# A change to a kernel

A Trainium2 kernel in raw Bass. Each change is traced through the code before it is run; then its result is given, and at the end why.

## The inputs

From the reference program:

~~~python
kernel_name = 'mk_seq_postln_d1_jaxref_r8_d81b5e'
_drawn_inputs = setup_inputs
def setup_inputs(seed: int=0):
    np.random.seed(seed)
    _w = jnp.asarray
    def _L0_attn_setup():
        import jax, jax.numpy as jnp
        import numpy as np
        D_MODEL = 128
        D_STATE = 128
        BATCH = 8
        SEQ = 512
        key = jax.random.key(seed)
        ks = jax.random.split(key, 10)
        s = 0.1
        return {'x': jax.random.normal(ks[0], (BATCH, SEQ, D_MODEL), dtype=jnp.float32), 'Wi': jax.random.normal(ks[1], (D_STATE, D_MODEL), dtype=jnp.float32) * 0.02, 'bi': jnp.zeros((D_STATE,), dtype=jnp.float32), 'Ws': jax.random.normal(ks[2], (D_STATE, D_MODEL), dtype=jnp.float32) * 0.02, 'bs': jnp.zeros((D_STATE,), dtype=jnp.float32), 'Wo': jax.random.normal(ks[3], (D_MODEL, D_STATE), dtype=jnp.float32) * 0.02, 'bo': jnp.zeros((D_MODEL,), dtype=jnp.float32), 'A': jax.random.normal(ks[4], (D_STATE, D_STATE), dtype=jnp.float32) * s, 'B': jax.random.normal(ks[5], (D_STATE, D_STATE), dtype=jnp.float32) * s, 'C': jax.random.normal(ks[6], (D_STATE, D_STATE), dtype=jnp.float32) * s}
    _L0_attn_in = _L0_attn_setup()
    def _L0_ffn_setup():
        import jax, jax.numpy as jnp
        import numpy as np
        DIM = 128
        HIDDEN = 384
        SCALE = 1.0 / 127.0
        def _dequant(w_int, dtype):
            return w_int.astype(dtype) * jnp.asarray(SCALE, dtype)
        key = jax.random.key(seed)
        k_x, k_g, k_u, k_d = jax.random.split(key, 4)
        x = jax.random.normal(k_x, (4, 256, DIM), dtype=jnp.float32)
        w_gate = jax.random.randint(k_g, (HIDDEN, DIM), -127, 128, dtype=jnp.int32)
        w_up = jax.random.randint(k_u, (HIDDEN, DIM), -127, 128, dtype=jnp.int32)
        w_down = jax.random.randint(k_d, (DIM, HIDDEN), -127, 128, dtype=jnp.int32)
        return {'x': x, 'w_gate': w_gate, 'w_up': w_up, 'w_down': w_down}
    _L0_ffn_in = _L0_ffn_setup()
    _d = {'L0_attn_x': _L0_attn_in['x'], 'L0_attn_Wi': _L0_attn_in['Wi'], 'L0_attn_bi': _L0_attn_in['bi'], 'L0_attn_Ws': _L0_attn_in['Ws'], 'L0_attn_bs': _L0_attn_in['bs'], 'L0_attn_Wo': _L0_attn_in['Wo'], 'L0_attn_bo': _L0_attn_in['bo'], 'L0_attn_A': _L0_attn_in['A'], 'L0_attn_B': _L0_attn_in['B'], 'L0_attn_C': _L0_attn_in['C'], 'L0_ffn_w_gate': _L0_ffn_in['w_gate'], 'L0_ffn_w_up': _L0_ffn_in['w_up'], 'L0_ffn_w_down': _L0_ffn_in['w_down']}
    _x0 = _d['L0_attn_x']
    _d['L0_attn_x'] = jax.random.normal(jax.random.fold_in(jax.random.key(seed), 1), (8, 512, 128), dtype=_x0.dtype)
    del _x0
    return _d
def setup_inputs(seed=0):
    import zlib
    import numpy as np
    out = dict(_drawn_inputs(seed))
    spreads = {'L0_attn_bi': (0.0, 0.1), 'L0_attn_bs': (0.0, 0.1), 'L0_attn_bo': (0.0, 0.1)}
    factors = {}
    for name, (base, spread) in spreads.items():
        noise = np.random.default_rng([zlib.crc32(name.encode()), seed]).standard_normal(out[name].shape)
        drawn = base * np.exp(spread * noise) if base else spread * noise
        out[name] = jnp.asarray(drawn.astype(out[name].dtype))
    for name, factor in factors.items():
        out[name] = (out[name] * factor).astype(out[name].dtype)
    return out
~~~

## The kernel

This version passes the check below. Parts that the changes do not touch are left out, as marked.

~~~python
import concourse.bass as bass
from concourse import mybir
from contextlib import ExitStack
BATCH, SEQ, D, HIDDEN = 8, 512, 128, 384
STEPS = 16
BLK = STEPS * BATCH
NBLK = SEQ // STEPS
HT = HIDDEN // D
EPS = 1e-5
SCALE = 1.0 / 127.0
RSQRT_MAGIC = 0x5F3759DF - 0x40000000 - 0x00400000
NEWTON = 3
# ... lines 13 to 21 stand in the diff
def post_ln_recurrent_block(nc, x_t, w_chain, w_out, bo_row, w_gate_up, w_down, out):
# ... lines 23 to 28 stand in the diff
            return ctx.enter_context(nc.sbuf_tensor(name, shape, dt))
        def bank(name):
            return ctx.enter_context(nc.psum_tensor(name, [128, 512], fp32))
        def sem(name):
            return ctx.enter_context(nc.semaphore(name))
        x_sb = sb("x_sb", [D, SEQ * BATCH])
        wc = sb("wc", [D, 4 * D + 2])
        A_T, B_T, Wi, Ws = (wc[:, i * D:(i + 1) * D] for i in range(4))
        bs_col, bi_col = wc[:, 4 * D:4 * D + 1], wc[:, 4 * D + 1:4 * D + 2]
        wo = sb("wo", [D, 2 * D])
        C, Wo_T = wo[:, 0:D], wo[:, D:2 * D]
        bo_sb = sb("bo_sb", [1, D])
        wgu_int = sb("wgu_int", [D, 2 * HIDDEN], int32)
        wd_int = sb("wd_int", [D, HT * D], int32)
        wgu = sb("wgu", [D, 2 * HIDDEN])
        wd = sb("wd", [D, HT * D])
        prev_x_T = sb("prev_x_T", [D, 2 * D])
        AWs_T, BWi_T = prev_x_T[:, 0:D], prev_x_T[:, D:2 * D]
        WoC_T = sb("WoC_T", [D, D])
        mix_x_T = sb("mix_x_T", [D, D])
# ... lines 49 to 55 stand in the diff
        ident = sb("ident", [128, 128])
        x_blk = sb("x_blk", [D, 2, BATCH + BLK])
        h = sb("h", [D, 2, BLK])
        x1 = sb("x1", [BLK, 2, D])
        x1_T = sb("x1_T", [D, BLK])
        th = sb("th", [D, HT, BLK])
        gt = sb("gt", [D, HT, BLK])
        hid = sb("hid", [D, HT, BLK])
        y = sb("y", [BLK, 2, D])
        stats = sb("stats", [BLK, 2, 6])
# ... lines 66 to 77 stand in the diff
        warm_ps = bank("warm_ps")
        def mix(parity):
            return mix_bank[parity][:, 0:D]
        def x1T(parity):
            return mix_bank[parity][:, D:D + BLK]
        def z(k, i, parity):
            at = i * BATCH
            if isinstance(k, int) and k == 0 and i == 0:
                return mix_bank[0][:, 0:BATCH]
# ... lines 87 to 101 stand in the diff
        z_ready = sem("z_ready")
        h_ready = sem("h_ready")
        mix_ready = sem("mix_ready")
        x1_ready = sem("x1_ready")
        x1T_ready, x1T_copied = sem("x1T_ready"), sem("x1T_copied")
        gate_ready, up_ready = sem("gate_ready"), sem("up_ready")
        th_ready = sem("th_ready")
        hid_ready = sem("hid_ready")
        down_ready = sem("down_ready")
        y_ready = sem("y_ready")
# ... lines 112 to 118 stand in the diff
        def _(sp):
            sp.dma_start(wc[:, D:2 * D], w_chain[:, D:2 * D]).then_inc(bwi_loaded, 16)
            sp.dma_start(wc[:, 0:D], w_chain[:, 0:D]).then_inc(aws_loaded, 16)
            sp.wait_ge(bwi_loaded, 32)
# ... lines 123 to 125 left out
            sp.dma_start(wo[:], w_out[:, :]).then_inc(wo_loaded, 16)
            sp.dma_start(bo_sb[:], bo_row[:, :]).then_inc(wo_loaded, 16)
# ... lines 128 to 130 left out
            sp.dma_start(wd_int[:], w_down[:, :]).then_inc(ffn_loaded, 16)
# ... lines 132 to 136 left out
            def store(k, parity):
                sp.wait_ge(y_ready, k + 2)
                sp.dma_start(out[bass.ds(k * BLK, BLK), :], y[:, parity, :]).then_inc(y_stored[parity], 16)
# ... lines 140 to 148 left out
            store(LAST - 1, 0)
            store(LAST, 1)
            for parity in range(2):
                sp.wait_ge(y_stored[parity], 16 * (NBLK // 2))
        @block.gpsimd
        def _(pool):
            nc.gpsimd.memset(ones[:], 1.0).then_inc(consts_ready, 1)
            pool.wait_ge(consts_ready, 1)
            nc.gpsimd.affine_select(out=ident[:], in_=ones[:], compare_op=ALU.is_equal, fill=0.0,
                                    base=0, pattern=[[-1, 128]],
                                    channel_multiplier=1).then_inc(consts_ready, 1)
            nc.gpsimd.affine_select(out=row0[:], in_=ones[:], compare_op=ALU.is_equal, fill=0.0,
# ... lines 161 to 171 stand in the diff
                    pool.wait_ge(x_blk_used, k - 1)
                if first and parity == 0:
                    nc.gpsimd.tensor_copy(x_blk[:, parity, BATCH:BATCH + BLK],
# ... lines 175 to 180 left out
            copy_x(0, 0, first=True)
            pool.wait_ge(x_loaded[1], 16)
            copy_x(1, 1, first=True)
# ... lines 184 to 188 left out
                copy_x(j * 2, 0)
                copy_x(j * 2 + 1, 1)
            pool.wait_ge(x_loaded[4], 16)
# ... lines 192 to 201 stand in the diff
            act.dma_start(wc[:, 2 * D:3 * D], w_chain[:, 2 * D:3 * D]).then_inc(bwi_loaded, 16)
            act.dma_start(wc[:, 3 * D:4 * D + 2], w_chain[:, 3 * D:4 * D + 2]).then_inc(aws_loaded, 16)
            act.dma_start(x_sb[:, a:b], x_t[:, a:b]).then_inc(x_loaded[0], 16)
            nc.scalar.preload_act_table(TANH)
            def chain_tanh(k, i, parity):
                act.wait_ge(z_ready, k * STEPS + i + 1)
                nc.scalar.activation(h[:, parity, i * BATCH:(i + 1) * BATCH],
                                     z(k, i, parity), TANH).then_inc(h_ready, 1)
            def gate_tanh(k, j):
                act.wait_ge(gate_ready, k + 1)
                nc.scalar.activation(th[:, j, :], gate_ps[:, j * BLK:(j + 1) * BLK], TANH,
                                     scale=0.5).then_inc(th_ready, 1)
            def period(k, parity, ffn=True):
                for i in range(STEPS):
                    chain_tanh(k, i, parity)
                    if ffn and 10 <= i < 10 + HT:
                        gate_tanh(k - 1, i - 10)
            period(0, 0, ffn=False)
            period(1, 1)
            with nc.scalar.Fori(1, NBLK // 2 - 1) as j:
# ... lines 222 to 234 stand in the diff
                for c in range(0, D, COLS):
                    last = nc.tensor.matmul(out[c:c + COLS, :], lhsT[:, c:c + COLS], rhs,
                                            start=start, stop=stop, skip_group_check=True)
                return last
            def chain_step(k, i, parity):
                at = i * BATCH
                rhs = h[:, parity, at - BATCH:at] if i else h[:, 1 - parity, BLK - BATCH:BLK]
                pe.wait_ge(h_ready, k * STEPS + i)
                mm(z(k, i, parity), A_T, rhs, start=False,
                   stop=True).then_inc(z_ready, 1)
            def pre_x(k, parity):
                pe.wait_ge(x_blk_ready, k + 1)
                mm(pre[parity][:, 0:BLK], BWi_T, x_blk[:, parity, BATCH:BATCH + BLK],
                   start=True, stop=False)
            def pre_prev_x(parity):
                mm(pre[parity][:, 0:BLK], AWs_T, x_blk[:, parity, 0:BLK], start=False, stop=False)
            def pre_bias(parity):
# ... lines 252 to 264 stand in the diff
            def mix_h(parity):
                mm(mix(parity), h[:, parity, :], WoC_T[:], start=False,
                   stop=True).then_inc(mix_ready, 1)
            def turn_x1(k, parity):
                pe.wait_ge(x1_ready, k + 1)
                mm(x1T(parity), x1[:, parity, :], ident[:], start=True,
                   stop=True).then_inc(x1T_ready, 1)
            def gate(k, j):
                pe.wait_ge(x1T_copied, k + 1)
                last = mm(gate_ps[:, j * BLK:(j + 1) * BLK], wgu[:, j * D:(j + 1) * D], x1_T[:],
                          start=True, stop=True)
                if j == HT - 1:
                    last.then_inc(gate_ready, 1)
            def up(j):
                last = mm(up_ps[:, j * BLK:(j + 1) * BLK], wgu[:, HIDDEN + j * D:HIDDEN + (j + 1) * D],
                          x1_T[:], start=True, stop=True)
                if j == HT - 1:
                    last.then_inc(up_ready, 1)
            def residual(k):
                pe.wait_ge(y_ready, k + 1)
# ... lines 285 to 290 stand in the diff
                    last.then_inc(down_ready, 1)
            def period(k, parity, down_job=True):
                for i in range(STEPS):
                    chain_step(k, i, parity)
                    if not down_job and 1 <= i < 5:
                        keep_warm(WARM)
                    if i == 0:
                        mix_h(1 - parity)
                    if i == 1 and down_job:
                        residual(k - 2)
                    if 2 <= i < 2 + HT and down_job:
                        down(k - 2, i - 2)
                    if i == 5:
                        pre_x(k + 1, 1 - parity)
                    if i == 6:
                        turn_x1(k - 1, 1 - parity)
                    if i == 7:
# ... lines 308 to 314 stand in the diff
                        gate(k - 1, 2)
                    if 10 <= i < 10 + HT:
                        up(i - 10)
                    if i == 13:
                        pre_bias(1 - parity)
                    if i == 14:
                        mix_bias(parity)
                    if i == 15:
                        mix_x(parity)
            for columns in (496, 496, 496, 496, 496, 288):
                keep_warm(columns)
            pe.wait_ge(bwi_loaded, 32)
            mm(gate_ps[:, 0:D], Wi, B_T, start=True, stop=True).then_inc(products, 1)
            pe.wait_ge(aws_loaded, 32)
            mm(up_ps[:, 0:D], Ws, A_T, start=True, stop=True).then_inc(products, 1)
            mm(z(0, 0, 0), B_T, bi_head[:, 0:BATCH], start=True, stop=False)
            pe.wait_ge(folded, 1)
            pe.wait_ge(x_loaded[0], 16)
            mm(z(0, 0, 0), BWi_T, x_sb[:, 0:BATCH], start=False, stop=True).then_inc(z_ready, 1)
# ... lines 334 to 336 left out
            pe.wait_ge(folded, 2)
            mm(pre[1][:, BATCH:HEAD], AWs_T, x_sb[:, 0:HEAD - BATCH], start=False, stop=True)
            for i in range(1, STEPS):
# ... lines 340 to 342 left out
                if i == 1:
                    mm(pre[0][:, HEAD:BLK], BWi_T, x_sb[:, HEAD:BLK], start=True, stop=False)
                    mm(down_ps[:, 0:1], A_T, bs_col, start=True, stop=False)
                    mm(down_ps[:, 0:1], B_T, bi_col, start=False, stop=True).then_inc(products, 1)
                if i == 2:
                    mm(pre[0][:, HEAD:BLK], AWs_T, x_sb[:, HEAD - BATCH:BLK - BATCH], start=False,
                       stop=False)
                if i == 4:
                    pe.wait_ge(folded, 3)
                    mm(pre[0][:, HEAD:BLK], ident[:], z_wide[:, HEAD:BLK], start=False, stop=True)
                if i == 5:
                    pre_x(1, 1)
                if i == 6:
                    pre_prev_x(1)
# ... lines 357 to 363 stand in the diff
                    mm(up_ps[:, 0:D], Ws, WoC_T[:], start=True, stop=True).then_inc(products, 1)
                if i == 12:
                    nc.tensor.matmul(down_ps[0:1, 0:D], bs_col, WoC_T[:], start=True, stop=True,
                                     skip_group_check=True).then_inc(products, 1)
                if i == 14:
                    pe.wait_ge(folded, 6)
                    mix_bias(0)
                if i == 15:
                    mix_x(0)
            period(1, 1, down_job=False)
            period(2, 0)
# ... lines 375 to 383 stand in the diff
                    mix_h(0)
                if i == 1:
                    residual(LAST - 2)
# ... lines 387 to 453 stand in the diff
        def _(dve):
            class Counter:
                at = 0
            def signal(ins):
                Counter.at = Counter.at + 1
                ins.then_inc(dve_step, 1)
                return Counter.at
# ... lines 461 to 466 left out
            def ln_moments(n, before):
                dve.wait_ge(dve_step, before)
# ... lines 469 to 471 left out
            def ln_half(n, before):
                mean, var, nh, r, t = scratch(n)
                dve.wait_ge(dve_step, before)
                return signal(nc.vector.tensor_scalar(nh, var, EPS, -0.5, ALU.add, ALU.mult))
            def ln_guess(n, before):
                mean, var, nh, r, t = scratch(n)
                dve.wait_ge(dve_step, before)
                return signal(nc.vector.tensor_scalar(r.bitcast(int32), nh.bitcast(int32), -0.5,
                                                      float(RSQRT_MAGIC), ALU.mult, ALU.add))
            def ln_first(n, before):
                mean, var, nh, r, t = scratch(n)
                dve.wait_ge(dve_step, before)
# ... lines 484 to 486 left out
            def ln_square(n, before):
                mean, var, nh, r, t = scratch(n)
                dve.wait_ge(dve_step, before)
                return signal(nc.vector.tensor_tensor(t, rs[:, n, 2:3], r, ALU.mult))
            def ln_improve_pair(n, before):
                mean, var, nh, r, t = scratch(n)
                dve.wait_ge(dve_step, before)
# ... lines 494 to 496 left out
            def ln_improve(n, before):
                mean, var, nh, r, t = scratch(n)
                dve.wait_ge(dve_step, before)
                return signal(nc.vector.scalar_tensor_tensor(out=r, in0=t, scalar=1.5, in1=r,
                                                             op0=ALU.add, op1=ALU.mult))
            def ln_out(dst, v, n, before, done):
                mean, var, nh, r, t = scratch(n)
                dve.wait_ge(dve_step, before)
                nc.vector.tensor_scalar(dst, v, mean, r, ALU.subtract, ALU.mult).then_inc(done, 1)
            def ln_root(n, at):
                at = ln_first(n, ln_guess(n, ln_half(n, ln_moments(n, at))))
                at = ln_improve_pair(n, at)
                at = ln_improve_pair(n, ln_square(n, at))
# ... lines 510 to 512 left out
            def norm1(k, parity):
                dve.wait_ge(mix_ready, k + 1)
                v = mix(parity)
                ln_out(x1[:, parity, :], v, 0, ln_root(0, ln_stats(v, 0)), x1_ready)
            def copy_x1T(k, parity):
                dve.wait_ge(x1T_ready, k + 1)
                nc.vector.tensor_copy(x1_T[:], x1T(parity)).then_inc(x1T_copied, 1)
            def tiles(ps):
                return ps[:, 0:HT * BLK].rearrange("p (j n) -> p j n", j=HT)
            def gated_tiles(k):
                dve.wait_ge(th_ready, HT * (k + 1))
                return signal(nc.vector.scalar_tensor_tensor(
                    out=gt[:], in0=th[:], scalar=1.0, in1=tiles(gate_ps), op0=ALU.add, op1=ALU.mult))
            def hidden_tiles(k, gated):
                dve.wait_ge(dve_step, gated)
                dve.wait_ge(up_ready, k + 1)
                nc.vector.tensor_tensor(hid[:], gt[:], tiles(up_ps), ALU.mult).then_inc(hid_ready, 1)
            def hidden(k):
                hidden_tiles(k, gated_tiles(k))
            def norm2(k, parity, stored=None, down_ps=down_ps):
                dve.wait_ge(down_ready, k + 1)
                v = down_ps[:, 0:D]
                root = ln_root(1, ln_stats(v, 1))
                if stored is not None:
                    dve.wait_ge(y_stored[parity], stored * 16)
                ln_out(y[:, parity, :], v, 1, root, y_ready)
            dve.wait_ge(products, 1)
            nc.vector.tensor_copy(BWi_T, gate_ps[:, 0:D]).then_inc(folded, 1)
            dve.wait_ge(products, 2)
            nc.vector.tensor_copy(AWs_T, up_ps[:, 0:D]).then_inc(folded, 1)
            dve.wait_ge(products, 3)
            z_copied = signal(nc.vector.tensor_copy(z_col[:], down_ps[:, 0:1]))
            dve.wait_ge(consts_ready, 9)
# ... lines 546 to 563 stand in the diff
            norm2(0, 0)
            hidden(1)
            norm1(2, 0)
            copy_x1T(2, 0)
            norm2(1, 1)
            hidden(2)
            ahead = Counter.at
            per_period = 2 * LN_OPS + 1
            def period(k, parity, stored):
                norm1(k - 1, 1 - parity)
                copy_x1T(k - 1, 1 - parity)
                norm2(k - 2, parity, stored)
                hidden(k - 1)
            with nc.vector.Fori(2, NBLK // 2 - 1) as j:
                Counter.at = (j - 2) * (2 * per_period) + ahead
                period(j * 2, 0, j - 1)
                period(j * 2 + 1, 1, j - 1)
# ... lines 581 to 652 stand in the diff
    import concourse.bacc as bacc
    from concourse.bass_utils import run_bass_kernel_spmd
    cat = np.concatenate
    arrays = {
# ... lines 657 to 662 left out
        "w_down": np.transpose(np.reshape(np.transpose(L0_ffn_w_down), (HT, D, D)), (1, 0, 2)).reshape(D, HT * D),
# ... lines 664 to 666 left out
    ins = [nc.dram_tensor(n, a.shape, mybir.dt.from_np(a.dtype), kind="ExternalInput").ap()
# ... lines 668 to 671 left out
    rows = r.results[0]["out"]
    return np.ascontiguousarray(np.transpose(np.reshape(rows, (SEQ, BATCH, D)), (1, 0, 2)))
~~~

## The check

Each version is built for the chip and then run in the instruction-level simulator with its race detector on. The run must end, and the outputs must be finite and agree with the reference within bounds. A version can fail by a data race, a semaphore race, a deadlock, NaN or inf, wrong values, a read of memory that it has not written, or a refusal by the build. The simulator fills memory that was never written with NaN and refuses most reads of bytes that still belong to an earlier tile. The race detector takes semaphore waits and drains, with what follows from them, as order. Queue order serves between TensorE's matmuls and transposes, except in the row-tile case below; on another engine it does not order a compute instruction's write after an earlier compute instruction's read, whatever the distance. It also counts as data races, when nothing orders them, two engines on one PSUM bank and 32-partition quadrant, reads included; two matmuls from different row tiles of one tiling mode into one bank and quadrant; and two Pool instructions in which different Q7 cores both read or both write the same 16 partitions, the cores being counted from each operand's start partition. A wait on an engine's compute instruction covers its earlier compute instructions. Most reads of SBUF or PSUM bytes last written under another tensor's name are refused, padding included.

## Change 1, to the kernel above

~~~diff
--- before.py
+++ after.py
@@ -13,9 +13,10 @@
 X_EARLY = 8
 X_CHUNKS = [(0, BLK), (BLK, 2 * BLK), (2 * BLK, 4 * BLK), (4 * BLK, X_EARLY * BLK),
             (X_EARLY * BLK, SEQ * BATCH)]
-EARLY = 96
+EARLY = 72
 LATE = BLK - EARLY
-TAIL_WARM = 3
+TAIL_WARM = 4
+EPS_COLUMN = (D * EPS) ** 0.5
 WARM = 512
 COLS = 32
 HEAD = 40
@@ -23,6 +24,8 @@
     fp32, int32 = mybir.dt.float32, mybir.dt.int32
     ALU = mybir.AluOpType
     TANH = mybir.ActivationFunctionType.Tanh
+    SQUARE = mybir.ActivationFunctionType.Square
+    COPY = mybir.ActivationFunctionType.Copy
     ctx = ExitStack()
     with ctx:
         def sb(name, shape, dt=fp32):
@@ -49,7 +52,7 @@
         z_col = sb("z_col", [D, 1])
         z_wide = sb("z_wide", [D, BLK])
         bi_head, bs_head = (c.to_broadcast([D, HEAD - BATCH]) for c in (bi_col, bs_col))
-        out_bias = sb("out_bias", [D, D])
+        out_bias = sb("out_bias", [D, D + 1])
         warm = nc.const_aps.tensor(1.0, [128, 512], mybir.dt.bfloat16)
         ones = sb("ones", [128, BLK])
         row0 = sb("row0", [128, BLK])
@@ -66,12 +69,21 @@
         mv = sb("mv", [BLK, 2, 2])
         rs = sb("rs", [BLK, 2, 4])
         minus_half = sb("minus_half", [BLK, 1])
-        stats_eps = sb("stats_eps", [BLK, 4, 9])
-        mean_var = sb("mean_var", [BLK, 4, 2])
-        root = sb("root", [BLK, 4])
-        less_mean = sb("less_mean", [BLK, 2, D])
-        centred = sb("centred", [BLK, 2, D])
-        diag = sb("diag", [BLK, BLK])
+        stats_eps = sb("stats_eps", [BLK, 3, 9])
+        mean_var = sb("mean_var", [BLK, 3, 2])
+        square_sum = sb("square_sum", [BLK, 3, 1])
+        squares = sb("squares", [BLK, D + 1])
+        root = sb("root", [BLK, 6])
+        mean_stats = sb("mean_stats", [D, 2, 6])
+        mean_of = sb("mean_of", [D, 2, 2])
+        wd_mean = sb("wd_mean", [D, HT])
+        sum_T = sb("sum_T", [D, BLK])
+        raw = sb("raw", [D, 2 * HT, LATE])
+        scaled = sb("scaled", [D, 2 * HT, LATE])
+        th_late = sb("th_late", [D, HT, LATE])
+        gate_up = sb("gate_up", [D, HT, LATE])
+        gt_early = sb("gt_early", [D, HT, EARLY])
+        hid_last = sb("hid_last", [D, HT, BLK])
         pre = [bank("pre_even"), bank("pre_odd")]
         mix_bank = [bank("mix_even"), bank("mix_odd")]
         gate_ps, up_ps, down_ps = (bank(n) for n in ("gate_ps", "up_ps", "down_ps"))
@@ -87,15 +99,18 @@
             if isinstance(k, int) and k == 0 and at < HEAD:
                 return pre[1][:, at:at + BATCH]
             return pre[parity][:, at:at + BATCH]
-        late_mix = pre[0][EARLY:BLK, 0:D]
-        late_x1T = pre[0][:, D:D + LATE]
-        late_gate, late_up = pre[1], mix_bank[0]
+        last_sum_T = pre[0][:, 0:BLK]
+        late_sum = mix_bank[0][0:LATE, 0:D + 1]
+        early_roots = mix_bank[1][:, D:D + EARLY]
+        late_roots = mix_bank[1][:, 2 * D:2 * D + LATE]
+        late_raw = pre[1][:, 0:2 * HT * LATE]
         last_down = warm_ps
         bwi_loaded, aws_loaded, wo_loaded, ffn_loaded = sem("bwi_loaded"), sem("aws_loaded"), sem("wo_loaded"), sem("ffn_loaded")
         x_loaded = [sem(f"x_loaded{i}") for i in range(len(X_CHUNKS))]
         consts_ready = sem("consts_ready")
         products = sem("products")
         folded = sem("folded")
+        centred = sem("centred")
         weights_ready = sem("weights_ready")
         x_blk_ready = sem("x_blk_ready")
         x_blk_used = sem("x_blk_used")
@@ -112,7 +127,10 @@
         y_stored = [sem("y_stored_even"), sem("y_stored_odd")]
         dve_step = sem("dve_step")
         var_ready, root_ready = sem("var_ready"), sem("root_ready")
-        centred_ready, diag_ready = sem("centred_ready"), sem("diag_ready")
+        squares_ready = sem("squares_ready")
+        sum_T_ready, sum_T_copied = sem("sum_T_ready"), sem("sum_T_copied")
+        roots_spread = sem("roots_spread")
+        raw_ready, raw_copied, scaled_ready = sem("raw_ready"), sem("raw_copied"), sem("scaled_ready")
         LAST = NBLK - 1
         block = ctx.enter_context(nc.Block())
         @block.sync
@@ -161,11 +179,12 @@
                                     base=0, pattern=[[0, BLK]],
                                     channel_multiplier=1).then_inc(consts_ready, 1)
             nc.gpsimd.memset(out_bias[:], 0.0).then_inc(consts_ready, 1)
+            pool.wait_ge(consts_ready, 4)
             nc.gpsimd.memset(minus_half[:], -0.5).then_inc(consts_ready, 1)
             nc.gpsimd.memset(stats_eps[:, :, 6:8], 0.0).then_inc(consts_ready, 1)
             nc.gpsimd.memset(stats_eps[:, :, 8:9], D * EPS).then_inc(consts_ready, 1)
-            nc.gpsimd.memset(centred[:], 0.0).then_inc(consts_ready, 1)
-            nc.gpsimd.memset(diag[:], 0.0).then_inc(consts_ready, 1)
+            nc.gpsimd.memset(root[:], 0.0).then_inc(consts_ready, 1)
+            nc.gpsimd.memset(out_bias[0:1, D:D + 1], EPS_COLUMN).then_inc(consts_ready, 1)
             pool.wait_ge(consts_ready, 9)
             def copy_x(k, parity, first=False):
                 if not first:
@@ -192,10 +211,15 @@
             with nc.gpsimd.Fori(X_EARLY // 2, NBLK // 2) as j:
                 copy_x(j * 2, 0)
                 copy_x(j * 2 + 1, 1)
-            for n, (a, b) in enumerate(((0, EARLY), (EARLY, BLK), (0, BLK), (0, BLK))):
+            def power(n, rows, var):
+                nc.gpsimd.tensor_tensor(root[0:rows, n:n + 1], var, minus_half[0:rows, :],
+                                        ALU.pow).then_inc(root_ready, 1)
+            for n, rows in enumerate((BLK, BLK, EARLY)):
                 pool.wait_ge(var_ready, n + 1)
-                nc.gpsimd.tensor_tensor(root[a:b, n:n + 1], mean_var[a:b, n, 1:2], minus_half[a:b, :],
-                                        ALU.pow).then_inc(root_ready, 1)
+                power(n, rows, mean_var[0:rows, n, 1:2])
+            for n, rows in enumerate((LATE, BLK, BLK)):
+                pool.wait_ge(squares_ready, n + 1)
+                power(3 + n, rows, square_sum[0:rows, n, :])
         @block.scalar
         def _(act):
             a, b = X_CHUNKS[0]
@@ -222,13 +246,27 @@
                 period(j * 2, 0)
                 period(j * 2 + 1, 1)
             period(LAST - 1, 0)
-            period(LAST, 1)
+            for i in range(STEPS):
+                chain_tanh(LAST, i, 1)
+                if 9 <= i < 9 + HT:
+                    gate_tanh(LAST - 1, i - 9)
+            def square_sums(n, rows, v):
+                nc.scalar.activation(squares[0:rows, :], v, SQUARE, scale=D ** -0.5,
+                                     accum_out=square_sum[0:rows, n, :]).then_inc(squares_ready, 1)
             act.wait_ge(gate_ready, LAST + 1)
             nc.scalar.activation(th[:, :, 0:EARLY], gate_ps[:, 0:HT * BLK].rearrange(
                 "p (j n) -> p j n", j=HT)[:, :, 0:EARLY], TANH, scale=0.5).then_inc(th_ready, 1)
-            act.wait_ge(gate_ready, LAST + 2)
-            nc.scalar.activation(th[:, :, EARLY:BLK], late_gate[:, 0:HT * LATE].rearrange(
-                "p (j n) -> p j n", j=HT), TANH, scale=0.5).then_inc(th_ready, 1)
+            act.wait_ge(mix_ready, LAST + 2)
+            square_sums(0, LATE, late_sum)
+            act.wait_ge(raw_ready, 1)
+            nc.scalar.activation(raw[:], late_raw.rearrange("p (j n) -> p j n", j=2 * HT),
+                                 COPY).then_inc(raw_copied, 1)
+            act.wait_ge(down_ready, LAST)
+            square_sums(1, BLK, down_ps[:, 0:D + 1])
+            act.wait_ge(scaled_ready, 1)
+            nc.scalar.activation(th_late[:], scaled[:, 0:HT, :], TANH, scale=0.5).then_inc(th_ready, 1)
+            act.wait_ge(down_ready, LAST + 1)
+            square_sums(2, BLK, last_down[:, 0:D + 1])
         @block.tensor
         def _(pe):
             def mm(out, lhsT, rhs, start, stop):
@@ -252,13 +290,14 @@
                 mm(pre[parity][:, 0:BLK], ident[:], z_wide[:], start=False, stop=True)
             def keep_warm(columns):
                 mm(warm_ps[:, 0:columns], warm[:, 0:128], warm[:, 0:columns], start=True, stop=True)
-            def mm_part(out, lhsT, rhs, tiles, start, stop):
-                for c in tiles:
-                    last = nc.tensor.matmul(out[c:c + COLS, :], lhsT[:, c:c + COLS], rhs,
+            def mm_rows(out, lhsT, rhs, rows, start, stop):
+                for c in range(0, rows, COLS):
+                    d = min(c + COLS, rows)
+                    last = nc.tensor.matmul(out[c:d, :], lhsT[:, c:d], rhs,
                                             start=start, stop=stop, skip_group_check=True)
                 return last
             def mix_bias(parity):
-                mm(mix(parity), row0[:], out_bias[:], start=True, stop=False)
+                mm(mix(parity), row0[:], out_bias[:, 0:D], start=True, stop=False)
             def mix_x(parity):
                 mm(mix(parity), x_blk[:, parity, BATCH:BATCH + BLK], mix_x_T[:], start=False,
                    stop=False).then_inc(x_blk_used, 1)
@@ -285,6 +324,8 @@
                 mm(down_ps[:, 0:D], x1_T[:], ident[:], start=True, stop=False)
             def down(k, j):
                 pe.wait_ge(hid_ready, k + 1)
+                if isinstance(k, int) and k == 0:
+                    pe.wait_ge(weights_ready, 2)
                 last = mm(down_ps[:, 0:D], hid[:, j, :], wd[:, j * D:(j + 1) * D],
                           start=False, stop=(j == HT - 1))
                 if j == HT - 1:
@@ -308,7 +349,7 @@
                         pre_prev_x(1 - parity)
                     if i == 8:
                         if not down_job:
-                            pe.wait_ge(weights_ready, 2)
+                            pe.wait_ge(weights_ready, 1)
                         gate(k - 1, 0)
                         gate(k - 1, 1)
                     if i == 9:
@@ -357,7 +398,7 @@
                 if i == 7:
                     pre_bias(1)
                 if i == 9:
-                    pe.wait_ge(wo_loaded, 32)
+                    pe.wait_ge(centred, 1)
                     mm(gate_ps[:, 0:D], C, Wo_T, start=True, stop=True).then_inc(products, 1)
                 if i == 11:
                     pe.wait_ge(folded, 4)
@@ -375,9 +416,19 @@
             with nc.tensor.Fori(1, NBLK // 2 - 1) as j:
                 period(j * 2 + 1, 1)
                 period(j * 2 + 2, 0)
-            early_tiles, late_tiles = range(0, EARLY, COLS), range(EARLY, BLK, COLS)
-            late_bank = pre[0][:, 0:D]
             x_last = x_blk[:, 1, BATCH:BATCH + BLK]
+            early_h, late_h = h[:, 1, 0:EARLY], h[:, 1, EARLY:BLK]
+            def early(out, weights, j):
+                return mm(out[:, j * BLK:j * BLK + EARLY], weights, x1_T[:, 0:EARLY], start=True, stop=True)
+            def late(n, weights):
+                return mm(late_raw[:, n * LATE:(n + 1) * LATE], weights, sum_T[:, EARLY:BLK],
+                          start=True, stop=True)
+            def spread_roots(out, n, rows):
+                return mm(out, root[:, n:n + 1].to_broadcast([BLK, D]), ident[:, 0:rows], start=True, stop=True)
+            def eps_column(out):
+                return mm(out[:, D:D + 1], row0[:], out_bias[:, D:D + 1], start=True, stop=True)
+            gate_w = [wgu[:, j * D:(j + 1) * D] for j in range(HT)]
+            up_w = [wgu[:, HIDDEN + j * D:HIDDEN + (j + 1) * D] for j in range(HT)]
             for i in range(STEPS):
                 chain_step(LAST, i, 1)
                 if i == 0:
@@ -387,67 +438,65 @@
                 if 2 <= i < 2 + HT:
                     down(LAST - 2, i - 2)
                 if i == 5:
-                    mm_part(mix(1), row0[:], out_bias[:], early_tiles, start=True, stop=False)
-                    mm_part(late_bank, row0[:], out_bias[:], late_tiles, start=True, stop=False)
+                    mm(last_sum_T, out_bias[:, 0:D], ones[:], start=True, stop=False)
+                    turn_x1(LAST - 1, 0)
                 if i == 6:
-                    turn_x1(LAST - 1, 0)
+                    mm(last_sum_T, mix_x_T[:], x_last, start=False, stop=False)
+                    mm_rows(mix(1), row0[:], out_bias[:, 0:D], EARLY, start=True, stop=False)
                 if i == 7:
-                    mm_part(mix(1), x_last, mix_x_T[:], early_tiles, start=False, stop=False)
-                    mm_part(late_bank, x_last, mix_x_T[:], late_tiles, start=False, stop=False)
-                if i == 8:
                     gate(LAST - 1, 0)
                     gate(LAST - 1, 1)
+                if i == 8:
+                    gate(LAST - 1, 2)
+                    mm_rows(mix(1), x_last[:, 0:EARLY], mix_x_T[:], EARLY, start=False, stop=False)
                 if i == 9:
-                    gate(LAST - 1, 2)
-                if i in (10, 11):
-                    up(i - 10)
+                    mm_rows(mix(1), early_h, WoC_T[:], EARLY, start=False, stop=True).then_inc(mix_ready, 1)
+                    mm(last_sum_T[:, 0:EARLY], WoC_T[:], early_h, start=False,
+                       stop=True).then_inc(sum_T_ready, 1)
+                if i == 10:
+                    up(0)
+                    up(1)
+                if i == 11:
+                    up(2)
+                    mm_rows(late_sum, row0[:], out_bias[:], LATE, start=True, stop=False)
                 if i == 12:
-                    mm_part(mix(1), h[:, 1, :], WoC_T[:], early_tiles, start=False,
-                            stop=True).then_inc(mix_ready, 1)
+                    mm_rows(late_sum[:, 0:D], x_last[:, EARLY:BLK], mix_x_T[:], LATE, start=False, stop=False)
+                    pe.wait_ge(y_ready, LAST)
+                    eps_column(down_ps)
+                    residual(LAST - 1)
                 if i == 13:
-                    up(2)
+                    pe.wait_ge(root_ready, 3)
+                    spread_roots(early_roots, 2, EARLY).then_inc(roots_spread, 1)
                 if i == 14:
-                    residual(LAST - 1)
+                    keep_warm(WARM)
                 if i == 15:
-                    keep_warm(WARM)
+                    pe.wait_ge(x1T_copied, LAST + 1)
+                    for j in range(HT):
+                        last = early(gate_ps, gate_w[j], j)
+                    last.then_inc(gate_ready, 1)
             pe.wait_ge(h_ready, SEQ)
-            mm_part(late_bank, h[:, 1, :], WoC_T[:], late_tiles, start=False,
-                    stop=True).then_inc(mix_ready, 1)
-            pe.wait_ge(centred_ready, 1)
-            pe.wait_ge(diag_ready, 1)
-            mm(x1T(1)[:, 0:EARLY], centred[:, 0, :], diag[:, 0:EARLY], start=True,
-               stop=True).then_inc(x1T_ready, 1)
+            mm_rows(late_sum[:, 0:D], late_h, WoC_T[:], LATE, start=False, stop=True).then_inc(mix_ready, 1)
+            mm(last_sum_T[:, EARLY:BLK], WoC_T[:], late_h, start=False, stop=True).then_inc(sum_T_ready, 1)
+            pe.wait_ge(hid_ready, LAST)
+            for j in range(HT):
+                last = early(up_ps, up_w[j], j)
+            last.then_inc(up_ready, 1)
+            pe.wait_ge(sum_T_copied, 1)
+            for n, weights in enumerate(gate_w + up_w):
+                last = late(n, weights)
+            last.then_inc(raw_ready, 1)
             for j in range(HT):
                 down(LAST - 1, j)
-            def early(out, weights, j):
-                return mm(out[:, j * BLK:j * BLK + EARLY], weights, x1_T[:, 0:EARLY], start=True, stop=True)
-            def late(out, weights, j):
-                return mm(out[:, j * LATE:(j + 1) * LATE], weights, x1_T[:, EARLY:BLK], start=True, stop=True)
-            gate_w = [wgu[:, j * D:(j + 1) * D] for j in range(HT)]
-            up_w = [wgu[:, HIDDEN + j * D:HIDDEN + (j + 1) * D] for j in range(HT)]
-            pe.wait_ge(x1T_copied, LAST + 1)
-            early(gate_ps, gate_w[0], 0)
-            early(gate_ps, gate_w[1], 1)
-            early(gate_ps, gate_w[2], 2).then_inc(gate_ready, 1)
-            early(up_ps, up_w[0], 0)
-            pe.wait_ge(centred_ready, 2)
-            pe.wait_ge(diag_ready, 2)
-            mm(late_x1T, centred[:, 1, :], diag[:, EARLY:BLK], start=True, stop=True).then_inc(x1T_ready, 1)
-            early(up_ps, up_w[1], 1)
-            early(up_ps, up_w[2], 2).then_inc(up_ready, 1)
-            pe.wait_ge(x1T_copied, LAST + 2)
-            late(late_gate, gate_w[0], 0)
-            late(late_gate, gate_w[1], 1)
-            late(late_gate, gate_w[2], 2).then_inc(gate_ready, 1)
-            late(late_up, up_w[0], 0)
-            late(late_up, up_w[1], 1)
-            late(late_up, up_w[2], 2).then_inc(up_ready, 1)
+            pe.wait_ge(root_ready, 4)
+            spread_roots(late_roots, 3, LATE).then_inc(roots_spread, 1)
             for _ in range(TAIL_WARM):
                 keep_warm(384)
+            eps_column(last_down)
+            pe.wait_ge(x1T_copied, LAST + 2)
             mm(last_down[:, 0:D], x1_T[:], ident[:], start=True, stop=False)
             for j in range(HT):
                 pe.wait_ge(hid_ready, LAST + 2 + j)
-                last = mm(last_down[:, 0:D], hid[:, j, :], wd[:, j * D:(j + 1) * D],
+                last = mm(last_down[:, 0:D], hid_last[:, j, :], wd[:, j * D:(j + 1) * D],
                           start=False, stop=(j == HT - 1))
             last.then_inc(down_ready, 1)
         @block.vector
@@ -546,18 +595,38 @@
             dve.wait_ge(dve_step, z_copied)
             nc.vector.tensor_scalar(z_wide[:], ones[:], z_col[:], None, ALU.mult).then_inc(folded, 1)
             dve.sem_inc(y_ready, 1)
+            def without_mean(v, n):
+                rows = v.shape[0]
+                at = signal(nc.vector.bn_stats(mean_stats[0:rows, n, :], v))
+                dve.wait_ge(dve_step, at)
+                at = signal(nc.vector.bn_aggr(mean_of[0:rows, n, :], mean_stats[0:rows, n, :]))
+                dve.wait_ge(dve_step, at)
+                return nc.vector.tensor_scalar(v, v, mean_of[0:rows, n, 0:1], None, ALU.subtract)
+            dve.wait_ge(wo_loaded, 32)
+            without_mean(Wo_T, 0).then_inc(centred, 1)
+            bo_centred = signal(without_mean(bo_sb[:], 1))
             dve.wait_ge(products, 4)
             nc.vector.tensor_copy(WoC_T[:], gate_ps[:, 0:D]).then_inc(folded, 1)
             dve.wait_ge(products, 5)
-            nc.vector.tensor_tensor(mix_x_T[:], ident[:], up_ps[:, 0:D], ALU.add).then_inc(folded, 1)
+            nc.vector.scalar_tensor_tensor(out=mix_x_T[:], in0=ident[:], scalar=-1.0 / D,
+                                           in1=up_ps[:, 0:D], op0=ALU.add, op1=ALU.add).then_inc(folded, 1)
             dve.wait_ge(products, 6)
-            nc.vector.tensor_tensor(out_bias[0:1, :], bo_sb[:], down_ps[0:1, 0:D],
+            dve.wait_ge(dve_step, bo_centred)
+            nc.vector.tensor_tensor(out_bias[0:1, 0:D], bo_sb[:], down_ps[0:1, 0:D],
                                     ALU.add).then_inc(folded, 1)
             dve.wait_ge(ffn_loaded, 32)
             nc.vector.tensor_scalar(wgu[:], wgu_int[:], SCALE, None, ALU.mult).then_inc(weights_ready, 1)
-            nc.vector.tensor_scalar(wd[:], wd_int[:], SCALE, 0.5, ALU.mult, ALU.mult).then_inc(weights_ready, 1)
+            wd_scaled = signal(nc.vector.tensor_scalar(wd[:], wd_int[:], SCALE, 0.5, ALU.mult, ALU.mult))
+            wd_tiles = wd[:].rearrange("p (j n) -> p j n", j=HT)
             norm1(0, 0)
             copy_x1T(0, 0)
+            dve.wait_ge(dve_step, wd_scaled)
+            at = signal(nc.vector.tensor_reduce(wd_mean[:], wd_tiles, mybir.AxisListType.X, ALU.add))
+            dve.wait_ge(dve_step, at)
+            at = signal(nc.vector.tensor_scalar(wd_mean[:], wd_mean[:], -1.0 / D, None, ALU.mult))
+            dve.wait_ge(dve_step, at)
+            nc.vector.tensor_tensor(wd_tiles, wd_tiles, wd_mean[:].to_broadcast([D, HT, D]),
+                                    ALU.add).then_inc(weights_ready, 1)
             hidden(0)
             norm1(1, 1)
             copy_x1T(1, 1)
@@ -581,72 +650,65 @@
             Counter.at = ahead + (NBLK - 6) * per_period
             period(LAST - 1, 0, NBLK // 2 - 2)
             def last_stats(n, rows, v):
-                return signal(nc.vector.bn_stats(stats_eps[rows, n, 0:6], v))
-            def last_moments(n, rows, before):
-                dve.wait_ge(dve_step, before)
-                nc.vector.bn_aggr(mean_var[rows, n, :], stats_eps[rows, n, :]).then_inc(var_ready, 1)
-            def take_mean(n, rows, dst, v):
-                dve.wait_ge(var_ready, n + 1)
-                return nc.vector.tensor_scalar(dst, v, mean_var[rows, n, 0:1], None, ALU.subtract)
-            def root_diag(n, rows):
+                at = signal(nc.vector.bn_stats(stats_eps[0:rows, n, 0:6], v))
+                dve.wait_ge(dve_step, at)
+                nc.vector.bn_aggr(mean_var[0:rows, n, :], stats_eps[0:rows, n, :]).then_inc(var_ready, 1)
+            def times_root(dst, v, n):
                 dve.wait_ge(root_ready, n + 1)
-                nc.vector.tensor_tensor(diag[rows, rows], ident[rows, rows],
-                                        root[rows, n:n + 1].to_broadcast([rows.stop - rows.start] * 2),
-                                        ALU.mult).then_inc(diag_ready, 1)
-            def last_out(parity, n, taken):
-                dve.wait_ge(root_ready, n + 1)
-                dve.wait_ge(dve_step, taken)
-                nc.vector.tensor_tensor(y[:, parity, :], less_mean[:, parity, :],
-                                        root[:, n:n + 1].to_broadcast([BLK, D]),
-                                        ALU.mult).then_inc(y_ready, 1)
-            first, late, every = slice(0, EARLY), slice(EARLY, BLK), slice(0, BLK)
-            norm1(LAST - 1, 0)
+                return nc.vector.tensor_tensor(dst, v, root[:, n:n + 1].to_broadcast([BLK, D]), ALU.mult)
+            def by_tiles(roots, tiles, columns):
+                return roots.rearrange("p (j n) -> p j n", j=1).to_broadcast([D, tiles, columns])
+            dve.wait_ge(mix_ready, LAST)
+            last_stats(0, BLK, mix(0))
+            times_root(x1[:, 0, :], mix(0), 0).then_inc(x1_ready, 1)
+            dve.wait_ge(down_ready, LAST - 1)
+            last_stats(1, BLK, down_ps[:, 0:D])
             copy_x1T(LAST - 1, 0)
-            norm2(LAST - 2, 1, NBLK // 2 - 2)
+            dve.wait_ge(y_stored[1], 16 * (NBLK // 2 - 2))
+            times_root(y[:, 1, :], down_ps[:, 0:D], 1).then_inc(y_ready, 1)
             dve.wait_ge(mix_ready, LAST + 1)
-            last_moments(0, first, last_stats(0, first, mix(1)[first, :]))
-            take_mean(0, first, centred[first, 0, :], mix(1)[first, :]).then_inc(centred_ready, 1)
+            last_stats(2, EARLY, mix(1)[0:EARLY, :])
+            dve.wait_ge(sum_T_ready, 1)
+            early_sum = signal(nc.vector.tensor_copy(sum_T[:, 0:EARLY], last_sum_T[:, 0:EARLY]))
             gated = gated_tiles(LAST - 1)
-            root_diag(0, first)
+            dve.wait_ge(dve_step, early_sum)
+            dve.wait_ge(roots_spread, 1)
+            nc.vector.tensor_tensor(x1_T[:, 0:EARLY], sum_T[:, 0:EARLY], early_roots,
+                                    ALU.mult).then_inc(x1T_copied, 1)
             hidden_tiles(LAST - 1, gated)
-            dve.wait_ge(mix_ready, LAST + 2)
-            last_moments(1, late, last_stats(1, late, late_mix))
-            dve.wait_ge(x1T_ready, LAST + 1)
-            nc.vector.tensor_copy(x1_T[:, 0:EARLY], x1T(1)[:, 0:EARLY]).then_inc(x1T_copied, 1)
-            take_mean(1, late, centred[late, 1, :], late_mix).then_inc(centred_ready, 1)
-            root_diag(1, late)
-            dve.wait_ge(down_ready, LAST)
-            other = last_stats(2, every, down_ps[:, 0:D])
-            dve.wait_ge(x1T_ready, LAST + 2)
-            nc.vector.tensor_copy(x1_T[:, EARLY:BLK], late_x1T).then_inc(x1T_copied, 1)
-            last_moments(2, every, other)
+            dve.wait_ge(sum_T_ready, 2)
+            nc.vector.tensor_copy(sum_T[:, EARLY:BLK], last_sum_T[:, EARLY:BLK]).then_inc(sum_T_copied, 1)
             dve.wait_ge(th_ready, HT * LAST + 1)
             gated = signal(nc.vector.scalar_tensor_tensor(
-                out=gt[:, :, first], in0=th[:, :, first], scalar=1.0, in1=tiles(gate_ps)[:, :, first],
+                out=gt_early[:], in0=th[:, :, 0:EARLY], scalar=1.0, in1=tiles(gate_ps)[:, :, 0:EARLY],
                 op0=ALU.add, op1=ALU.mult))
             dve.wait_ge(dve_step, gated)
             dve.wait_ge(up_ready, LAST + 1)
-            nc.vector.tensor_tensor(hid[:, :, first], gt[:, :, first], tiles(up_ps)[:, :, first],
+            nc.vector.tensor_tensor(hid_last[:, :, 0:EARLY], gt_early[:], tiles(up_ps)[:, :, 0:EARLY],
                                     ALU.mult).then_inc(hid_ready, 1)
+            dve.wait_ge(raw_copied, 1)
+            dve.wait_ge(roots_spread, 2)
+            nc.vector.tensor_tensor(scaled[:, 0:HT, :], raw[:, 0:HT, :], by_tiles(late_roots, HT, LATE),
+                                    ALU.mult).then_inc(scaled_ready, 1)
+            at = signal(nc.vector.tensor_tensor(scaled[:, HT:2 * HT, :], raw[:, HT:2 * HT, :],
+                                                by_tiles(late_roots, HT, LATE), ALU.mult))
+            dve.wait_ge(scaled_ready, 1)
+            dve.wait_ge(dve_step, at)
+            multiplied = signal(nc.vector.tensor_tensor(gate_up[:], scaled[:, 0:HT, :], scaled[:, HT:2 * HT, :],
+                                                        ALU.mult))
+            dve.wait_ge(sum_T_copied, 1)
+            nc.vector.tensor_tensor(x1_T[:, EARLY:BLK], sum_T[:, EARLY:BLK], late_roots,
+                                    ALU.mult).then_inc(x1T_copied, 1)
+            dve.wait_ge(dve_step, multiplied)
             dve.wait_ge(th_ready, HT * LAST + 2)
-            gated = signal(nc.vector.scalar_tensor_tensor(
-                out=gt[:, :, late], in0=th[:, :, late], scalar=1.0,
-                in1=late_gate[:, 0:HT * LATE].rearrange("p (j n) -> p j n", j=HT),
-                op0=ALU.add, op1=ALU.mult))
-            dve.wait_ge(up_ready, LAST + 2)
-            dve.wait_ge(dve_step, gated)
             for j in range(HT):
-                nc.vector.tensor_tensor(hid[:, j, late], gt[:, j, late],
-                                        late_up[:, j * LATE:(j + 1) * LATE],
-                                        ALU.mult).then_inc(hid_ready, 1)
-            other = signal(take_mean(2, every, less_mean[:, 0, :], down_ps[:, 0:D]))
+                nc.vector.scalar_tensor_tensor(out=hid_last[:, j, EARLY:BLK], in0=th_late[:, j, :], scalar=1.0,
+                                               in1=gate_up[:, j, :], op0=ALU.add,
+                                               op1=ALU.mult).then_inc(hid_ready, 1)
             dve.wait_ge(y_stored[0], 16 * (NBLK // 2 - 1))
-            last_out(0, 2, other)
-            dve.wait_ge(down_ready, LAST + 1)
-            last_moments(3, every, last_stats(3, every, last_down[:, 0:D]))
-            other = signal(take_mean(3, every, less_mean[:, 1, :], last_down[:, 0:D]))
+            times_root(y[:, 0, :], down_ps[:, 0:D], 4).then_inc(y_ready, 1)
             dve.wait_ge(y_stored[1], 16 * (NBLK // 2 - 1))
-            last_out(1, 3, other)
+            times_root(y[:, 1, :], last_down[:, 0:D], 5).then_inc(y_ready, 1)
 def kernel(L0_attn_x, L0_attn_Wi, L0_attn_bi, L0_attn_Ws, L0_attn_bs, L0_attn_Wo, L0_attn_bo,
            L0_attn_A, L0_attn_B, L0_attn_C, L0_ffn_w_gate, L0_ffn_w_up, L0_ffn_w_down):
     import numpy as np
~~~

### Trace

1. The diff in order.
 - Constants: EARLY goes 96→72, so LATE = 56. TAIL_WARM is 4. EPS_COLUMN = sqrt(D*EPS) is new.
 - Buffers: `out_bias` gains column 128, `root` becomes [128,6], and the slot count of `stats_eps`/`mean_var` becomes 3. New SBUF: `square_sum`, `squares`, `mean_stats`, `mean_of`, `wd_mean`, `sum_T`, `raw`, `scaled`, `th_late`, `gate_up`, `gt_early`, `hid_last`.
 - PSUM: `last_sum_T` in pre[0], `late_sum` in mix_bank[0], both root spreads in mix_bank[1], `late_raw` in pre[1] (336 columns).
 - Semaphores: `squares_ready`, `sum_T_ready`, `sum_T_copied`, `roots_spread`, `raw_ready`, `raw_copied`, `scaled_ready`; `centred` now counts the weight centring.
 - Pool: a wait at 4, two changed memsets, six powers.
 - ACT: the tail gains squares and a copy, and its late tanh now reads `scaled`.
 - PE: weight waits move and the tail is rewritten.
 - DVE: setup centres weights and the tail is rewritten.

2. Algebra. `without_mean(Wo_T, 0)` removes each row's mean over the output features, so `WoC_T` rows sum to zero. `mix_x_T` becomes ident - 1/D + Ws.T@WoC_T, and the bias is centred too. The mixed row thus has zero mean, and norm1 in the loop subtracts about zero. `wd` rows are centred by adding -sum/D, and x1 is zero-mean, so the second sum is zero-mean too. Squares use scale D^-0.5: sum(v²)/D + EPS_COLUMN²/D = var + EPS. Values agree with layer norm.

3. Late columns. `late(n, weights)` multiplies the unnormalised `sum_T`; gate and up have no bias, so scaling each column by its root afterwards is exact. `spread_roots` gives out[d,r] = sum_p root[p]*ident[p,r] = root[r]. Do unwritten rows bring NaN? `memset(root[:], 0.0)` covers rows 72..127 of column 2 and 56..127 of column 3.

4. Pool constants: ones 1, ident 2, row0 3, out_bias 4, wait 4, then minus_half 5, two stats_eps 7, root 8, corner 9. The wait at 9 and the DVE's wait at 9 are met. The corner write starts at partition 0, and the wait at 4 orders it after the full memset. PE sees the corner through folded 6, set after the DVE's wait at 9.

5. Setup. `dve.wait_ge(wo_loaded, 32)` covers wo and bo. Each stage of `without_mean` waits on the stage before, and the in-place subtraction follows the bn_stats read. PE waits `centred` 1 before reading C and Wo_T. DVE reaches that after folded 3, which needs products 3 (PE at i = 1); PE stops for it only at i = 9, so there is no cycle. `bo_centred` is waited before the out_bias sum.

6. wd. `weights_ready` 1 covers wgu, and gate(0) needs only that. `down(0, j)` in period(2,0) has k = 0 as an int, so it waits 2. Reduce, scale and add each wait on `dve_step`. Counter grows by these signals before `ahead = Counter.at`, so the loop formula stays right. The form `wd_mean[:].to_broadcast([D, HT, D])` appends a dimension to a two-dimensional AP; the printed kernel shows no such use before, and the Trainium skill does not say. It stays a residual build risk.

7. Final period, first half (LAST = 31). DVE waits mix_ready 31, does stats, then `times_root(x1[:, 0, :], ...)` after root_ready 1; x1_ready becomes 31, which turn_x1(30) at i = 5 waits for. down_ready 30 comes from PE i = 2..4, ahead of turn_x1, so stats before copy_x1T cannot block. x1T_copied 31 releases the gates at i = 7; the third gate is at i = 8, and ACT asks at i = 9. No loop forms.

8. PSUM banks there. pre[0] is rewritten at i = 5: all its tanh reads are behind h_ready 31*16+5. mix(1) rows 0..71 are written from i = 6; DVE's last mix_bank[1] read (copy_x1T 29) lies behind x1T_copied 30, waited in period 30. late_sum at i = 11 overwrites mix_bank[0] after x1T_copied 31. early_h uses steps 0..8; chain_step(LAST,9) waits exactly those.

9. Row pieces: 72 gives pieces 0:32, 32:64, 64:72; 56 gives 0:32 and 32:56. Starts are quadrant-aligned, and K is always 128, so no row tiles arise. Does eps_column lose its value when `residual` clears the bank? The skill's PSUM page says first_mm clears bits, not data, over the bank; column 128 keeps its data and no later matmul adds there.

10. i = 12: `pe.wait_ge(y_ready, LAST)` needs 31. With the initial increment, the y for k = 29 brings the count to 31. That DVE op needs root_ready 2 and y_stored[1] at 14*16; stores 1,3,..,27 are 14. Its down_ps read is finished before eps_column.

11. i = 13: root_ready 3 follows var_ready 3, after DVE read mix(1); so writing early_roots into that bank is ordered. DVE then writes x1_T[:,0:72] after roots_spread 1, and PE's residual and ups of block 30 came earlier on PE. At i = 15 PE waits x1T_copied 32: DVE needed th_ready 93 from ACT i = 9..11, available. That wait also covers the `gated_tiles(30)` read of gate_ps and the `sum_T` early read of pre[0], so the later write of last_sum_T[:,72:] does not collide.

12. After the loop. up_ps is rewritten after hid_ready 31. pre[1] is rewritten after h_ready 512. ACT order: gate_ready 32, mix_ready 33, raw_ready 1, down_ready 31, scaled_ready 1, down_ready 32. PE: late_sum, sum_T 2, up_ready 32, wait sum_T_copied, raw_ready, down(30), root_ready 4, spread 2. DVE's scaled needs raw_copied and spread 2; neither waits on scaled. Pool's fourth power needs only the first squares. No cycle.

13. Shared banks late. mix_bank[1]: early_roots were read before x1T_copied 32, then PE writes late_roots, then DVE alone reads. down_ps: ACT's squares 1 come before root_ready 5, which the DVE read waits for. warm_ps: the same through root_ready 6. gate_ps: ACT's tanh precedes DVE by th_ready 94. late_sum is read by ACT only.

14. Counts: hid_ready early is 32, then 33, 34, 35, matching `LAST + 2 + j`. th_ready 95 is the late tanh. y_ready ends 32 and 33, matching store(30) and store(31). y_stored waits of 15*16 match 15 earlier stores per parity.

15. ACT's `squares` is written by square_sums 0 and 1 with no semaphore chain from the first to the second: raw_ready 1 and down_ready 31 do not depend on squares 0. Is that a race? The stated exclusion is a write after an earlier read, and nobody reads `squares`; the Trainium skill calls ScalarE strict FIFO. This is write after write in one queue with no reader, and the check's wording does not name it outright. Squares 1 to 2 is ordered through th_ready 95 and down_ready 32. A small risk stays open here.

16. Operand legality: DVE ops have at most one PSUM input (raw × late_roots, v × root, gt_early × up_ps). Pool touches only SBUF. In-place SBUF operands start at partition 0. WAR on hid, gt and th is avoided by new buffers or existing waits; `th` early is written after gate_ready 32, which covers the DVE read.

17. Weighing: no certain fault was found. The open items are the untested broadcast form (build) and the double write of `squares` (race). The riskiest new access, late_roots written into the bank DVE read for early_roots, is closed by `pe.wait_ge(x1T_copied, LAST + 1)`. The forecast is a pass.

Verdict before the run: it passes the check (chance of passing: 77 in 100).

### Result

The version failed with a data race.

~~~text
RaceCondition: Single-core race (core 0)
WRITE(squares) without proper synchronization with prior op WRITE(squares) which is Activation instruction #610, but this WRITE is only synchronized with Activation instructions through #608.
Prior Instruction I-525 : ACT Activation wait:S[mix_ready]>=33 out=[dt.float32@squares_set:[[129, 56], [1, 129]], dt.float32@square_sum_set:[[3, 56], [1, 1]]] in=[dt.float32@mix_even_set:[[512, 56], [1, 129]], 0, 0.08838834764831845, 0] func=ActivationFunctionType.Square  update:S[squares_ready]++1
Current Instruction I-529 : ACT Activation wait:S[down_ready]>=31 out=[dt.float32@squares_set:[[129, 128], [1, 129]], dt.float32@square_sum_set+1:[[3, 128], [1, 1]]] in=[dt.float32@down_ps_set:[[512, 128], [1, 129]], 0, 0.08838834764831845, 0] func=ActivationFunctionType.Square  update:S[squares_ready]++1
~~~

## Trying a fix

Step 15 found this fault and left it open: I-525 (`mix_ready` 33) and I-529 (`down_ready` 31) both write `squares`, and ordering reaches only #608, short of #610. Each call needs its own destination; a slot per `n` supplies it without another wait before the late tanh.

~~~diff
--- before.py
+++ after.py
@@ -73,5 +73,5 @@
         mean_var = sb("mean_var", [BLK, 3, 2])
         square_sum = sb("square_sum", [BLK, 3, 1])
-        squares = sb("squares", [BLK, D + 1])
+        squares = sb("squares", [BLK, 3, D + 1])
         root = sb("root", [BLK, 6])
         mean_stats = sb("mean_stats", [D, 2, 6])
@@ -252,5 +252,5 @@
                     gate_tanh(LAST - 1, i - 9)
             def square_sums(n, rows, v):
-                nc.scalar.activation(squares[0:rows, :], v, SQUARE, scale=D ** -0.5,
+                nc.scalar.activation(squares[0:rows, n, :], v, SQUARE, scale=D ** -0.5,
                                      accum_out=square_sum[0:rows, n, :]).then_inc(squares_ready, 1)
             act.wait_ge(gate_ready, LAST + 1)
~~~

The three calls pass n = 0, 1 and 2, so neither `squares` nor `square_sum` has bytes written twice. No semaphore count changes. The buffer grows by 2 * 129 * 4 = 1032 bytes per partition, which looks small against the printed tensors. The build got past the broadcast form. What remains is a later race or wrong value in the tail that this message hid; the other hand-overs recount as ordered, so a pass is likely. Chance of passing: 86 in 100.

The patched version passed the check.

The pass confirms that the shared bytes of `squares` were the fault, and no second one showed; the patched version was not run on a chip. Separate slots cure the overlap and add no wait. They give up 1032 bytes per partition. The try's sentence that each call needs its own destination asks for too much: only calls 0 and 1 need to be kept apart, since step 15 shows call 2 already ordered after call 1. No other printed place needs mending.

## Why change 1 failed

The deciding rule comes from the check: on ScalarE, order between two writes of the same bytes comes from semaphore waits and drains with what follows from them, and queue order serves only between TensorE's matmuls and transposes. Nothing protected these lines before the change, because the kernel had no `squares`.

No instruction reads `squares`; the results come from `square_sum[0:rows, n, :]`. Either order of the writes leaves the outputs alone, so on a chip this pair harms nothing.

The trace in hindsight. Step 15 found the exact pair and then let it go: "This is write after write in one queue with no reader, and the check's wording does not name it outright." The check's text lets queue order serve only "between TensorE's matmuls and transposes", and a data race needs no reader. The step had already shown that `raw_ready` 1 and `down_ready` 31 do not depend on squares 0, which settles the race. ScalarE's strict FIFO is queue order, which the detector does not take there.

Step 17 then called it an open item and forecast a pass. Step 15's sentence on squares 1 to 2 holds: ACT waits `down_ready` 32, PE before it `hid_ready` 33 to 35, and DVE before those `th_ready` 95, an ACT increment issued after call 1.

The broadcast `wd_mean[:].to_broadcast([D, HT, D])` raised in step 6 stands unchanged in the patched version, so it built.

To carry over. When a change adds repeated calls on an engine other than TensorE, check every output, the discarded elementwise output beside an `accum_out` included. For this checker two writes to the same bytes, unless both come from TensorE's matmuls and transposes outside the row-tile case, need a semaphore wait or a drain, or what follows from them, to order them, even if nothing reads the bytes; otherwise they must go to separate bytes.
